# A change to a kernel

A Trainium2 kernel in raw Bass. Each change is traced through the code before it is run; then its result is given, and at the end why.

## The inputs

From the reference program:

~~~python
kernel_name = 'mk_adaln_ffn_d2_seqx_r8_6ee376'
~~~

The reference program's inputs, by name, type and shape:

~~~text
x: float32 [32, 128, 128]
fside_BxS_0: float32 [32, 128]
cond_1024: float32 [32, 128]
L0_cond_coeffs: float32 [3, 3, 3]
L0_ffn_Wg: float32 [128, 8]
L0_ffn_bg: float32 [8]
L0_ffn_W1: float32 [8, 128, 256]
L0_ffn_b1: float32 [8, 256]
L0_ffn_W2: float32 [8, 256, 128]
L0_ffn_b2: float32 [8, 128]
L1_cond_Wx: float32 [128, 128]
L1_cond_Wh: float32 [128, 128]
L1_cond_b: float32 [128]
L1_ffn_ln_scale: float32 [128]
L1_ffn_ln_bias: float32 [128]
L1_ffn_gate_w: float32 [8, 128]
L1_ffn_Wg: float32 [8, 128, 256]
L1_ffn_Wu: float32 [8, 128, 256]
L1_ffn_Wd: float32 [8, 256, 128]
L1_ffn_sWg: float32 [128, 256]
L1_ffn_sWu: float32 [128, 256]
L1_ffn_sWd: float32 [256, 128]
~~~

## The kernel

This version passes the check below. Parts that the changes do not touch are left out, as marked.

~~~python
from contextlib import ExitStack
import concourse.bass as bass
from concourse import mybir
ALU = mybir.AluOpType
ACT = mybir.ActivationFunctionType
F32 = mybir.dt.float32
F32R = mybir.dt.float32r
I32 = mybir.dt.int32
U32 = mybir.dt.uint32
AX_X = mybir.AxisListType.X
P = 128
B, T, D = 32, 128, 128
E, HID, TOPK = 8, 256, 2
NC = HID // P
STEPS = 16
BLK = STEPS * B
TOK = T * B
NB = TOK // BLK
NT = BLK // P
GROUPS = (0,), (1, 2), (3, 4), (5, 6), (7,)
NG, GT = len(GROUPS), max(len(g) for g in GROUPS) * NT
EARLY, POOL_FACTORS = 2, 3
WARM = 5, 8, 12
TEMP = 5.0
EPS0, EPS1, LN_EPS = 1e-9, 1e-5, 1e-5
NEG = -3.0e38
ROW_GATE, ROW_LNS, ROW_LNB, ROW_CB, ROW_H0 = 0, 8, 9, 10, 32
SPLIT = 6
CUT = 2
ALL_SLOTS, FULL_SLOTS = TOPK * TOK // P + E - 1, (32, 40)
assert all(full <= TOPK * blocks * BLK // P - (E - 1) for full, blocks in zip(FULL_SLOTS, (GROUPS[CUT][-1] + 1, SPLIT)))
SLOTS = tuple(n for full in FULL_SLOTS for n in (full, ALL_SLOTS - full))
SEGMENTS = E, 2 * E, E, 2 * E
DONE = tuple(TOPK * blocks * BLK // P + E - 1 for blocks in (GROUPS[CUT][-1] + 1, SPLIT))
FIRST_SLOT = tuple(part * FULL_SLOTS[layer] for layer in range(2) for part in range(2))
SHARED_SLOTS = NT
READ = 4
WIDE = tuple(-(-n // READ) * READ for n in SLOTS)
ROWS_AT_COL, PADS_AT_COL = WIDE, tuple(2 * n for n in WIDE)
LAYER_SLOTS = ALL_SLOTS, ALL_SLOTS
REGION = TOK + P
ROW = D + 2
PAD_ROWS = E * REGION
PAD_DEST = 1.0e6
ROWS_RING, OUT_RING = 18, 12
AHEAD, ACT_LAG, DOWN_LAG = 3, (3, 2), (5, 4)
STATE_RING, SILU_RING, ACT_RING = 4, 3, 4
CONSTS = {}
for _name, _size in (("ident", P), ("tri", P), ("ones", P), ("center", P), ("ramp", E), ("region", E), ("ids", TOK // P * TOPK),
                     ("dest", max(LAYER_SLOTS)), ("full", TOK // P), ("whole", TOK // P), ("upto", 4 * E * E), ("slot", max(WIDE)), ("power", NT), ("pad", ROW)):
    CONSTS[_name] = slice(sum(s.stop - s.start for s in CONSTS.values()),
                          sum(s.stop - s.start for s in CONSTS.values()) + _size)
CONST_COLS = CONSTS["pad"].stop
ROWS_AT, COPY_ROWS_AT, RANKS_AT, LAST_RANKS_AT = 0, (1, 2), 1, 15
PAIR_AT, SILU_AT, DOWN_AT = (((2, 3), (5, 6)), ((8, 9), (11, 12))), (4, 10), ((13, 14), (15, 15))
LOGIT1_AT, ROUTER_TANH_AT = (4, 7), 12
TURN_X1_AT, COPY_X1_AT, XP_AT = 10, 11, (13, 14)
FILL = [{s: 2 for s in range(STEPS) if s not in (TURN_X1_AT, *XP_AT)}, {1: 2}, {1: 2}] + (NB - 4) * [{}] + [{1: 2, 10: 2}]
GAP_FILL = 20
VAR_STEP = 5
ONE_AT = {0: (1,), 1: (4,)}, {0: (2, 3), 1: (5, 6, 7)}
def scatter_step(m):
    return min(2 * STEPS + 3 + 2 * m, STEPS * NB)
POST_AT = {"logits": 3, "one": 4, "two": 5, "gates": 8, "rows": 9, "ranks": 11, "blocks": 14, "slots": 16}
RANKS_ROW = POST_AT["ranks"] + AHEAD - SHARED_SLOTS
SCATTER_AT, PADS_AT = [0] * NT * TOPK + list(range(NT * TOPK, 2 * NT * TOPK)), (20, 32)
LOADED_TOGETHER = range(2, NB, 2)
def load_of(n):
    return n if n < 2 else n - n % 2
def rows_at(q):
    first = q + AHEAD - SHARED_SLOTS
    rows = range(first if q >= SHARED_SLOTS else 0, first + 1) if q >= SHARED_SLOTS - 1 else ()
    return [r for r in rows if r < LAYER_SLOTS[1]]
FIRST_X1_AT, FIRST_TURN_AT = 63, ALL_SLOTS + 1
HELD_ROWS = ALL_SLOTS // ROWS_RING * ROWS_RING + -(-BLK // ROW)
SUM_AT = 61, 64, 67
FIRST_OUT = 2
def b_use(n):
    return 2 * n
def step_col(s):
    return (s % 4) * P + (s // 4) * B
def ring_uses(place, size, count):
    return (count - place + size - 1) // size
def earlier(layer, place, size):
    return ring_uses(place, size, LAYER_SLOTS[0]) if layer else 0
def group_of(n):
    return next((g, blocks.index(n)) for g, blocks in enumerate(GROUPS) if n in blocks)
def tiles_of(layer, n):
    return NT if layer else len(GROUPS[n]) * NT
def tiles_on(layer, q, n):
    return sum(tiles_of(layer, m) for m in range(n) if m % (2 + layer) == q)
class Chain:
    def __init__(self, eng, sem):
        self.eng, self.sem, self.n = eng, sem, 0
    def __call__(self, ins):
        self.n += 1
        ins.then_inc(self.sem, 1)
        self.eng.wait_ge(self.sem, self.n)
def constant_tables():
    import numpy as np
    p, c = np.arange(P)[:, None], np.zeros((P, CONST_COLS), np.float32)
    c[:, CONSTS["ident"]] = np.eye(P)
    c[:, CONSTS["tri"]] = p < np.arange(P)
    c[:, CONSTS["ones"]] = 1.0
    c[:, CONSTS["center"]] = np.eye(P) - 1.0 / D
    c[:, CONSTS["ramp"]] = E - np.arange(E)
    c[:, CONSTS["region"]] = REGION * np.arange(E)
    t, k = np.divmod(np.arange(TOK // P * TOPK), TOPK)
    c[:, CONSTS["ids"]] = t // NT * BLK + p * NT + t % NT + k * TOK
    c[:, CONSTS["dest"]] = TOPK * TOK + P * np.arange(max(LAYER_SLOTS)) + p
    c[:, CONSTS["full"]] = P * np.arange(TOK // P)
    c[:, CONSTS["whole"]] = P * np.arange(TOK // P) + P - 1
    c[:, CONSTS["upto"]] = np.tril(np.ones((2 * E, 2 * E))).reshape(-1)
    c[:, CONSTS["slot"]] = np.arange(max(WIDE))
    c[:, CONSTS["power"]] = -0.5
    c[:, CONSTS["pad"].stop - 1] = PAD_DEST
    return c
def build(nc, consts, x, fside_BxS_0, cond_1024, L0_cond_coeffs, L0_ffn_Wg, L0_ffn_bg, L0_ffn_W1, L0_ffn_b1,
          L0_ffn_W2, L0_ffn_b2, L1_cond_Wx, L1_cond_Wh, L1_cond_b, L1_ffn_ln_scale, L1_ffn_ln_bias,
          L1_ffn_gate_w, L1_ffn_Wg, L1_ffn_Wu, L1_ffn_Wd, L1_ffn_sWg, L1_ffn_sWu, L1_ffn_sWd, out):
    regions = [nc.dram_tensor(f"regions{k}", (PAD_ROWS + P, ROW), F32, kind="Internal").ap() for k in range(2)]
    results = [nc.dram_tensor(f"results{k}", (TOPK * TOK + LAYER_SLOTS[k] * P, D), F32, kind="Internal").ap() for k in range(2)]
    with ExitStack() as ctx:
        def sb(name, shape, dt=F32):
            return ctx.enter_context(nc.sbuf_tensor(name, shape, dt))
        def sem(name):
            return ctx.enter_context(nc.semaphore(name))
        def by_layer(name):
            return [sem(f"{name}{k}") for k in range(2)]
        def by_part(name):
            return [sem(f"{name}{k}") for k in range(4)]
        def carve(buf, *shapes):
            at = 0
            for shape in shapes:
                size = 1
                for s in shape:
                    size *= s
                part, at = buf[:, at:at + size], at + size
                if len(shape) == 2:
                    part = part.rearrange("p (a b) -> p a b", a=shape[0])
                elif len(shape) == 4:
                    part = part.rearrange("p (a b c d) -> p a b c d", a=shape[0], b=shape[1], c=shape[2])
                yield part
        banks = ctx.enter_context(nc.psum_tensor("banks", [P, 8, BLK], F32))
        poly_ps = [banks[:, k, :] for k in (0, 1, 2, 3, 5)]
        turn_x_ps, bank_c, bank_b = banks[:, 6, :], banks[:, 4, :], banks[:, 7, :]
        param_ps, logit_ps = bank_b[:, 2 * P:3 * P], bank_b[:, P:2 * P]
        gate1_ps = banks[:, 3, 0:2 * E]
        pair_ps, acc, rnn_ps = banks[:, 0:2, :], banks[:, 2:4, :], banks[:, 5:7, :]
        up_ps, result_ps = banks[:, 0:2, :], banks[:, 2:4, :]
        turned_ps, act_turned_ps = banks[:, 4:6, :], banks[:, 6:8, :]
        most_ps = bank_b[:, 3 * P:3 * P + E]
        count_ps = banks[:, 0, 0:E], bank_c[:, 2 * P:2 * P + E], turned_ps[:, RANKS_ROW % 2, 2 * P:2 * P + E]
        def rank_ps(layer, n):
            return bank_b if layer == 0 else turned_ps[:, RANKS_ROW % 2, :] if n == NB - 1 else bank_c
        first_w = sb("first_w", [P, E * (3 * HID + D)])
        w1, w2, b1, b2 = (first_w[:, k * E * HID:min(k + 1, 3) * E * HID + k // 3 * E * D] for k in range(4))
        wgu, wd = sb("wgu", [P, E * 2 * HID]), sb("wd", [P, E * HID])
        wgu_hi, wgu_lo = sb("wgu_hi", [P, E * 2 * HID], F32R), sb("wgu_lo", [P, E * 2 * HID], F32R)
        sw_raw = sb("sw_raw", [P, 3 * HID])
        last_logits = sb("last_logits", [P, NT * E])
        wx, wh = sb("wx", [P, P]), sb("wh", [P, P])
        wgate0, gate_b0 = sb("wgate0", [P, E]), sb("gate_b0", [P, E])
        gate_b1, wgate1, wgate1c = sb("gate_b1", [P, E]), sb("wgate1", [P, E]), sb("wgate1c", [P, E])
        prow, pcol, lnb_tile = sb("prow", [P, P]), sb("pcol", [P, P]), sb("lnb_tile", [P, P])
        const_sb = sb("const_sb", [P, CONST_COLS])
        const = {k: const_sb[:, s] for k, s in CONSTS.items()}
        ident = const["ident"]
        coef, xpow = sb("coef", [96, 9]), sb("xpow", [96, D])
        ypow, scond, delta = sb("ypow", [96, 2, T]), sb("scond", [96, 3, T]), sb("delta", [96, B])
        hT, base = sb("hT", [P, (NB + 1) * BLK]), sb("base", [P, NB, BLK])
        parts_buf = sb("parts", [P, NB * TOPK * BLK])
        parts = parts_buf.rearrange("p (n k t) -> p n k t", n=NB, k=TOPK)
        sfac_buf, xT, hrow0 = carve(parts_buf, (3, BLK), (2, BLK), (2, GT, TOPK, ROW))
        sfac = sfac_buf[0:96, :, :]
        stream = sb("stream", [P, 3 * BLK])
        x1T, zt, z = (stream[:, k * BLK:(k + 1) * BLK] for k in range(3))
        hrow1, silu_out, gated, work = carve(first_w, (3, NT, TOPK, ROW), (2, BLK), (2, BLK), (1, 3 * BLK))
        def temporaries(d):
            buf = work[:, 0, :] if d >= 2 else stream[:, :]
            return carve(buf, (SEGMENTS[d], TOK // P), (SEGMENTS[d], SEGMENTS[d]), (WIDE[d], SEGMENTS[d]), (3, WIDE[d]))
        state_hi, state_lo = sb("state_hi", [P, STATE_RING, P], F32R), sb("state_lo", [P, STATE_RING, P], F32R)
        rt = {k: sb("rt_" + k, [P, GT, E]) for k in ("logit", "score", "one1", "d2", "two", "mask", "rank", "pick0", "pick1")}
        rt.update({k: sb("rt_" + k, [P, GT, E + 1]) for k in ("d", "th", "num", "den", "e")})
        rs = {k: sb("rs_" + k, [P, GT]) for k in ("m1", "s1", "s2", "sum", "top", "den", "inv")}
        picks = rt["pick0"], rt["pick1"]
        unused = sb("unused", [P, 1])
        stats, moments = sb("stats", [P, NT, 6]), sb("moments", [P, NT, 2])
        var, rstd = sb("var", [P, NT]), sb("rstd", [P, NT])
        hrows = [hrow0, hrow1]
        ids = const["ids"].rearrange("p (n t k) -> p n t k", n=NB, k=TOPK)
        poss = [[sb(f"pos{k}{q}", [P, (GT, NT)[k], TOPK], U32) for q in range(2 + k)] for k in range(2)]
        pos_f = sb("pos_f", [P, GT, TOPK])
        choices, new_choices = sb("choices", [P, E]), sb("new_choices", [P, E])
        before = [sb(f"before{q}", [P, NT, E]) for q in range(2)]
        over, used, left = sb("over", [P, E]), sb("used", [P, 2 * E + 1]), sb("left", [P, 2 * E])
        counts, ends, blocks = sb("counts", [P, 2 * E]), sb("ends", [P, 2 * E]), sb("blocks", [P, 2 * E])
        early_counts, all_counts = counts[:, 0:E], counts[:, E:2 * E]
        tables = [sb(f"table{k}", [P, PADS_AT_COL[k] + E], I32) for k in range(4)]
        rows = [next(carve(buf, (ROWS_RING, ROW))) for buf in (hT[:, BLK:], wgu)]
        silu_row, act_row, act_col = (sb(name, [P, size, HID]) for name, size in (
            ("silu_row", SILU_RING), ("act_row", ACT_RING), ("act_col", ACT_RING)))
        y_row = sb("y_row", [P, OUT_RING, D])
        y_dest = sb("y_dest", [P, OUT_RING], U32)
        state0 = sb("state0", [P, STATE_RING, P])
        (consts_in, params_in, cond_in, w1_in, w2_in, bias_in, wgu_in, wd_in, shared_in, small_in, rnn_w_in,
         parts0_in, y_out) = [
            sem(s) for s in ("consts_in", "params_in", "cond_in", "w1_in", "w2_in", "bias_in", "wgu_in", "wd_in", "shared_in",
                             "small_in", "rnn_w_in", "parts0_in", "y_out")]
        x_in = [sem(f"x_in{n}") for n in range(NB)]
        (cleared, sfac_ready, params_turned, pcol_copied, pcol_ready, gate1_ready, gate1_taken) = [
            sem(s) for s in ("cleared", "sfac_ready", "params_turned", "pcol_copied", "pcol_ready", "gate1_ready", "gate1_taken")]
        (x_turned, x_copied, poly_ready, poly_taken, z_ready, z_turned, z_copied, logits_ready) = [
            sem(s) for s in ("x_turned", "x_copied", "poly_ready", "poly_taken", "z_ready", "z_turned", "z_copied", "logits_ready")]
        rank_ready, rank_taken = by_layer("rank_ready"), by_layer("rank_taken")
        d_ready, th_ready, chosen_ready, gates_ready, pos_ready = [
            by_layer(s) for s in ("d_ready", "th_ready", "chosen_ready", "gates_ready", "pos_ready")]
        ends_ready, table_ready, pads_done = [by_part(s) for s in ("ends_ready", "table_ready", "pads_done")]
        sums_ready, most_counted, most_taken, counted = [sem(s) for s in ("sums_ready", "most_counted", "most_taken", "counted")]
        count_taken = sem("count_taken")
        scattered = [[[sem(f"scattered{k}{q}{pick}") for pick in range(TOPK)] for q in range(2 + k)] for k in range(2)]
        (x1_ready, x1_turned, x1_copied, rnn_ready, h_done, b_ready, b_free, var_ready, rstd_ready) = [
            sem(s) for s in ("x1_ready", "x1_turned", "x1_copied", "rnn_ready", "h_done", "b_ready", "b_free", "var_ready", "rstd_ready")]
        (pair_ready, silu_done, prod_done, down1_done, base_done, wgu_cast, wgu_split, high_ready, slot_silu) = [
            sem(s) for s in ("pair_ready", "silu_done", "prod_done", "down1_done", "base_done", "wgu_cast", "wgu_split", "high_ready", "slot_silu")]
        biased = sem("biased")
        turned, state_ready, up_ready, slot_act, act_turned, act_copied, result_ready, y_ready = [
            by_layer(s) for s in ("turned", "state_ready", "up_ready", "slot_act", "act_turned", "act_copied", "result_ready", "y_ready")]
        one_added, summed = sem("one_added"), sem("summed")
        rows_in = [sem(f"rows_in{s}") for s in range(ROWS_RING)]
        results_out = [sem(f"results_out{s}") for s in range(OUT_RING)]
        parts1_in = [sem(f"parts1_in{n}") for n in range(NB)]
        dve_chain, scatter_go = sem("dve_chain"), sem("scatter_go")
        def next_blocks(g):
            return GROUPS[g + 1] if g + 1 < NG else ()
        def hcols(n, off=0, size=BLK):
            return bass.ds((n + 1) * BLK + off, size)
        def counted_after(layer, n):
            return layer and {SPLIT - 1: 1, NB - 1: 2}.get(n)
        def table_values(eng, d, at, count, most):
            return nc.values_load_multi_w_load_instructions(
                tables[d][0:1, bass.ds(at, count)], engines=[eng.engine], min_val=0, max_val=most,
                skip_runtime_bounds_check_because="the vector engine clamped the table's values")[1]
        def shared(w, part, c):
            return w[:, part * HID + c * P:part * HID + (c + 1) * P]
        x_quarters = x.rearrange("b (n q r) d -> q b n (r d)", n=NB, q=4)
        y_quarters = out.rearrange("b (n q r) d -> q b n (r d)", n=NB, q=4)
        result_rows = [r[0:TOPK * TOK, :].rearrange("(k n p r) d -> n p k (r d)", k=TOPK, n=NB, r=NT) for r in results]
        block = ctx.enter_context(nc.Block())
        @block.sync
        def _(sp):
            def load_x(first, blocks):
                for q in range(4):
                    sp.dma_start(base[q * B:(q + 1) * B, first:first + blocks, :], x_quarters[q][:, first:first + blocks, :]).then_inc(
                        x_in[first], 16)
            def finish_regions(d):
                sp.wait_ge(ends_ready[d], 1)
                for row in table_values(sp, d, PADS_AT_COL[d], E, PAD_ROWS - P):
                    sp.dma_start(regions[d // 2][bass.ds(row, P), :], const["pad"]).then_inc(pads_done[d], 16)
            def slot_rows(d, middle=lambda: None):
                layer, start = d // 2, FIRST_SLOT[d]
                sp.wait_ge(table_ready[d], 1)
                for j in range(SLOTS[d]):
                    if j % READ == 0:
                        first_rows = table_values(sp, d, ROWS_AT_COL[d] + j, READ, PAD_ROWS)
                    if j == 0:
                        sent_until = (CUT + 1, NG, SPLIT, NB)[d]
                        for q, sent in enumerate(scattered[layer]):
                            for pick in range(TOPK):
                                sp.wait_ge(sent[pick], 16 * tiles_on(layer, q, sent_until))
                        if d % 2:
                            sp.wait_ge(pads_done[d], 16 * (E + 1))
                    r = start + j
                    if r >= ROWS_RING:
                        sp.wait_ge(y_ready[layer], layer * SHARED_SLOTS + r - ROWS_RING + 1)
                    s = r % ROWS_RING
                    sp.dma_start(rows[layer][:, s, :], regions[layer][bass.ds(first_rows[j % READ], P), :]).then_inc(rows_in[s], 16)
                    if j == PADS_AT[layer]:
                        middle()
            def results_landed(layer, count):
                for s in range(OUT_RING):
                    sp.wait_ge(results_out[s], 16 * (earlier(layer, s, OUT_RING) + ring_uses(s, OUT_RING, count)))
            def load_parts(n):
                sp.dma_start(parts[:, n, :, :], result_rows[1][n]).then_inc(parts1_in[n], 16)
            def load_weights():
                sp.dma_start(w1.rearrange("p (e h) -> p e h", e=E), L0_ffn_W1.rearrange("e d h -> d e h")).then_inc(w1_in, 16)
                for c in range(NC):
                    sp.dma_start(w2.rearrange("p (e c d) -> p e c d", c=NC, d=D)[:, :, c, :],
                                  L0_ffn_W2[:, c * P:(c + 1) * P, :].rearrange("e h d -> h e d")).then_inc(w2_in, 16)
                sp.dma_start(b1, L0_ffn_b1.rearrange("e h -> (e h)").partition_broadcast(P)).then_inc(bias_in, 16)
                sp.dma_start(b2, L0_ffn_b2.rearrange("e d -> (e d)").partition_broadcast(P)).then_inc(bias_in, 16)
                sp.dma_start(sw_raw[:, 0:HID], L1_ffn_sWg).then_inc(shared_in, 16)
                sp.dma_start(sw_raw[:, HID:2 * HID], L1_ffn_sWu).then_inc(shared_in, 16)
                sp.dma_start(sw_raw[:, 2 * HID:].rearrange("p (c d) -> p c d", c=NC), L1_ffn_sWd.rearrange("(c h) d -> h c d", c=NC)).then_inc(shared_in, 16)
                wgu_v = wgu.rearrange("p (e g h) -> p e g h", e=E, g=2)
                sp.dma_start(wgu_v[:, :, 0, :], L1_ffn_Wg.rearrange("e d h -> d e h")).then_inc(wgu_in, 16)
                sp.dma_start(wgu_v[:, :, 1, :], L1_ffn_Wu.rearrange("e d h -> d e h")).then_inc(wgu_in, 16)
                for c in range(NC):
                    sp.dma_start(wd.rearrange("p (e c d) -> p e c d", c=NC, d=D)[:, :, c, :],
                                  L1_ffn_Wd[:, c * P:(c + 1) * P, :].rearrange("e h d -> h e d")).then_inc(wd_in, 16)
                sp.dma_start(wx[:, :], L1_cond_Wx).then_inc(rnn_w_in, 16)
                sp.dma_start(wh[:, :], L1_cond_Wh).then_inc(rnn_w_in, 16)
            sp.dma_start(const_sb[:, :], consts).then_inc(consts_in, 16)
            sp.dma_start(xpow[B:, :], fside_BxS_0.unsqueeze(0).to_broadcast([2, B, D])).then_inc(cond_in, 16)
            load_x(0, 1)
            sp.wait_ge(cleared, 1)
            sp.dma_start(prow[ROW_H0:ROW_H0 + B, :], cond_1024).then_inc(params_in, 16)
            sp.dma_start(prow[ROW_GATE:ROW_GATE + E, :], L1_ffn_gate_w).then_inc(params_in, 16)
            for row, v in ((ROW_LNS, L1_ffn_ln_scale), (ROW_LNB, L1_ffn_ln_bias), (ROW_CB, L1_cond_b)):
                sp.dma_start(prow[row:row + 1, :], v.rearrange("(o d) -> o d", o=1)).then_inc(params_in, 16)
            sp.dma_start(wgate0[:, :], L0_ffn_Wg).then_inc(small_in, 16)
            sp.dma_start(gate_b0[:, :], L0_ffn_bg.rearrange("(o e) -> o e", o=1).partition_broadcast(P).squeeze(1)).then_inc(small_in, 16)
            load_x(1, 1)
            for first in LOADED_TOGETHER:
                load_x(first, 2)
            load_weights()
            sp.wait_ge(consts_in, 16)
            for layer, d in ((0, 1), (1, 3)):
                sp.dma_start(regions[layer][PAD_ROWS:PAD_ROWS + P, :], const["pad"]).then_inc(pads_done[d], 16)
            slot_rows(0, lambda: finish_regions(1))
            slot_rows(1)
            for n in range(NB):
                if n == 0:
                    results_landed(0, DONE[0])
                elif n == GROUPS[CUT][-1] + 1:
                    results_landed(0, LAYER_SLOTS[0])
                if n:
                    sp.wait_ge(parts0_in, 16 * n)
                sp.dma_start(parts[:, n, :, :], result_rows[0][n]).then_inc(parts0_in, 16)
            sp.wait_ge(wgu_split, E)
            slot_rows(2, lambda: finish_regions(3))
            slot_rows(3)
            results_landed(1, DONE[1])
            for n in range(SPLIT):
                load_parts(n)
            for n in range(FIRST_OUT):
                sp.wait_ge(summed, n + 1)
                for q in range(4):
                    sp.dma_start(y_quarters[q][:, n, :], base[q * B:(q + 1) * B, n, :]).then_inc(y_out, 16)
            results_landed(1, LAYER_SLOTS[1])
            for n in range(SPLIT, NB):
                load_parts(n)
            for n in range(FIRST_OUT, NB):
                sp.wait_ge(summed, n + 1)
                for q in (2, 3):
                    sp.dma_start(y_quarters[q][:, n, :], base[q * B:(q + 1) * B, n, :]).then_inc(y_out, 16)
            sp.wait_ge(y_out, NB * 4 * 16)
        @block.gpsimd
        def _(pool):
            pool.memset(prow[:, :], 0.0).then_inc(cleared, 1)
            def factor(n, c):
                pool.wait_ge(poly_ready, 3 * n - c)
                src = scond[:, c, n * STEPS:(n + 1) * STEPS].rearrange("p (q r) -> p r q", q=4)
                pool.tensor_tensor(
                    sfac[:, c, :].rearrange("p (r q b) -> p r q b", r=4, q=4),
                    src.unsqueeze(3).to_broadcast([96, 4, 4, B]),
                    delta[:, :].unsqueeze(1).unsqueeze(1).to_broadcast([96, 4, 4, B]),
                    ALU.mult).then_inc(sfac_ready, 1)
            def send(layer, n, t, k):
                ring = 2 + layer
                q = n % ring
                sent = tiles_on(layer, q, n) + t
                if layer and t:
                    pool.wait_ge(scattered[layer][q][k], 16 * sent)
                pool.indirect_dma_start(regions[layer], bass.IndirectOffsetOnAxis(ap=poss[layer][q][:, t, k:k + 1], axis=0),
                                        hrows[layer][:, q, t, k, :], None).then_inc(scattered[layer][q][k], 16)
            def scatter0(g):
                pool.wait_ge(z_copied, GROUPS[g][-1] + 1)
                pool.wait_ge(pos_ready[0], g + 1)
                pool.sem_inc(scatter_go, 1)
                for t in range(tiles_of(0, g)):
                    for k in range(TOPK):
                        send(0, g, t, k)
            def scatter1(m):
                n, i = divmod(m, NT * TOPK)
                if i == 0:
                    pool.wait_ge(b_free, b_use(n) + 1)
                    pool.wait_ge(pos_ready[1], n + 1)
                    pool.sem_inc(scatter_go, 1)
                if n < SPLIT:
                    pool.wait_ge(h_done, scatter_step(m) + 1)
                send(1, n, *divmod(i, TOPK))
            def inv_std(n):
                pool.wait_ge(var_ready, n + 1)
                pool.tensor_tensor(rstd[:, :], var[:, :], const["power"], ALU.pow).then_inc(rstd_ready, 1)
            def send_result(layer, r):
                s = r % OUT_RING
                pool.wait_ge(y_ready[layer], layer * SHARED_SLOTS + r + 1)
                pool.indirect_dma_start(results[layer], bass.IndirectOffsetOnAxis(ap=y_dest[:, s:s + 1], axis=0),
                                        y_row[:, s, :], None).then_inc(results_out[s], 16)
            pool.wait_ge(sfac_ready, 3)
            for n in range(1, POOL_FACTORS):
                for c in (2, 1, 0):
                    factor(n, c)
            for g in range(NG):
                scatter0(g)
            for r in range(LAYER_SLOTS[0]):
                send_result(0, r)
            m = 0
            for i in range(1, NB):
                inv_std(i - 1)
                while m < SPLIT * NT * TOPK and scatter_step(m) < STEPS * (i + 1) + VAR_STEP:
                    scatter1(m)
                    m += 1
            inv_std(NB - 1)
            for r in range(LAYER_SLOTS[1]):
                for i, at in enumerate(SCATTER_AT):
                    if at == r:
                        scatter1(SPLIT * NT * TOPK + i)
                send_result(1, r)
        @block.scalar
        def _(act):
            act.dma_start(ypow[:, 0, :], cond_1024.unsqueeze(0).to_broadcast([3, B, T])).then_inc(cond_in, 16)
            act.dma_start(coef[:, :], L0_cond_coeffs.rearrange("a b c -> a (b c)").unsqueeze(1).to_broadcast([3, B, 9])).then_inc(cond_in, 16)
            def load_tables(function):
                nc.scalar.activation(unused[:, :], pcol[:, 0:1], function)
            def copy_x(n):
                act.wait_ge(x_turned, n + 1)
                if n >= 2:
                    act.wait_ge(z_ready, n - 1)
                nc.scalar.copy(xT[:, n % 2, :], turn_x_ps).then_inc(x_copied, 1)
            def copy_z(n):
                g, part = group_of(n)
                act.wait_ge(z_turned, n + 1)
                if g >= 2 and part == 0:
                    for pick in range(TOPK):
                        act.wait_ge(scattered[0][g % 2][pick], 16 * tiles_on(0, g % 2, g))
                src, dst = bank_c.rearrange("p (t d) -> p t d", t=NT), hrow0[:, g % 2, part * NT:(part + 1) * NT, :, :]
                nc.scalar.copy(dst[:, :, :, D + 1:D + 2].squeeze(3), ids[:, n, :, :])
                for k in range(TOPK):
                    ins = nc.scalar.copy(hrow0[:, g % 2, part * NT:(part + 1) * NT, k, 0:D], src)
                ins.then_inc(z_copied, 1)
            def router_tanh(layer, n):
                act.wait_ge(d_ready[layer], n + 1)
                part = slice(0, tiles_of(layer, n))
                nc.scalar.activation(rt["th"][:, part, :], rt["d"][:, part, :], ACT.Tanh,
                                     scale=0.5 / (TEMP if layer == 0 else 1.0)).then_inc(th_ready[layer], 1)
            def cast_wgu(e):
                cols_e = slice(e * 2 * HID, (e + 1) * 2 * HID)
                nc.scalar.copy(wgu_hi[:, cols_e], wgu[:, cols_e]).then_inc(wgu_cast, 1)
            def copy_turned0(j):
                act.wait_ge(turned[0], j + 1)
                if j >= STATE_RING:
                    act.wait_ge(up_ready[0], j - STATE_RING + 1)
                nc.scalar.copy(state0[:, j % STATE_RING, :], turned_ps[:, j % 2, 0:P]).then_inc(state_ready[0], 1)
            def gelu(j):
                act.wait_ge(biased, j + 1)
                if j >= ACT_RING:
                    act.wait_ge(act_turned[0], j - ACT_RING + 1)
                nc.scalar.activation(act_row[:, j % ACT_RING, :], silu_row[:, j % SILU_RING, :], ACT.Gelu).then_inc(slot_act[0], 1)
            def copy_act(layer, j):
                act.wait_ge(act_turned[layer], j + 1)
                if j >= ACT_RING:
                    act.wait_ge(result_ready[layer], j - ACT_RING + 1)
                nc.scalar.copy(act_col[:, j % ACT_RING, :], act_turned_ps[:, j % 2, 0:HID]).then_inc(act_copied[layer], 1)
            def slots0():
                lag, count = ACT_LAG[0], LAYER_SLOTS[0]
                for j in range(AHEAD):
                    copy_turned0(j)
                for j in range(count + lag - 1):
                    if j + AHEAD < count:
                        copy_turned0(j + AHEAD)
                    if j >= lag:
                        copy_act(0, j - lag)
                    if j < count:
                        gelu(j)
                copy_x1(0)
                copy_act(0, count - 1)
            def tanh_step(n, p, s):
                act.wait_ge(rnn_ready, STEPS * n + s + 1)
                nc.scalar.activation(hT[:, hcols(n, step_col(s), B)], rnn_ps[:, p, step_col(s):step_col(s) + B],
                                     ACT.Tanh, bias=pcol[:, ROW_CB:ROW_CB + 1]).then_inc(h_done, 1)
            def copy_x1(n):
                act.wait_ge(x1_turned, n + 1)
                nc.scalar.copy(x1T, bank_c).then_inc(x1_copied, 1)
            def copy_rows(n, p, k):
                if k == 0:
                    act.wait_ge(b_ready, b_use(n) + 1)
                    if n >= 3:
                        for pick in range(TOPK):
                            act.wait_ge(scattered[1][n % 3][pick], 16 * NT * (n // 3))
                ins = nc.scalar.copy(hrow1[:, n % 3, :, k, 0:D], bank_b.rearrange("p (t d) -> p t d", t=NT))
                if k == TOPK - 1:
                    ins.then_inc(b_free, 1)
            def silu(n, c):
                w = NC * n + c
                act.wait_ge(pair_ready, 2 * w + 1)
                if n:
                    act.wait_ge(prod_done, w - 1)
                nc.scalar.activation(silu_out[:, c, :], pair_ps[:, 0, :], ACT.Silu).then_inc(silu_done, 1)
            def stream_body(i, p):
                post, ahead = i > 0, i + 1 < NB
                for s in range(STEPS):
                    tanh_step(i, p, s)
                    if post:
                        if s in COPY_ROWS_AT:
                            copy_rows(i - 1, 1 - p, COPY_ROWS_AT.index(s))
                        if s in SILU_AT:
                            silu(i - 1, SILU_AT.index(s))
                        if s == ROUTER_TANH_AT:
                            router_tanh(1, i - 1)
                    if ahead and s == COPY_X1_AT:
                        copy_x1(i + 1)
            def copy_logits(n):
                act.wait_ge(b_ready, b_use(n) + 2)
                nc.scalar.copy(last_logits[:, :], bank_b[:, 0:NT * E]).then_inc(b_free, 1)
            def round_turned(r):
                act.wait_ge(turned[1], r + 1)
                if r == 0:
                    act.wait_ge(wgu_split, E)
                if r >= STATE_RING:
                    act.wait_ge(up_ready[1], SHARED_SLOTS + r - STATE_RING + 1)
                nc.scalar.copy(state_hi[:, r % STATE_RING, :], turned_ps[:, r % 2, 0:P]).then_inc(high_ready, 1)
            def slot_silu_of(q):
                act.wait_ge(up_ready[1], q + 1)
                if q >= SILU_RING:
                    act.wait_ge(slot_act[1], q - SILU_RING + 1)
                nc.scalar.activation(silu_row[:, q % SILU_RING, :], up_ps[:, q % 2, 0:HID], ACT.Silu).then_inc(slot_silu, 1)
            def slots1():
                last, lag, count = NB - 1, ACT_LAG[1], SHARED_SLOTS + LAYER_SLOTS[1]
                for k in range(TOPK):
                    copy_rows(last, last % 2, k)
                for q in range(count):
                    slot_silu_of(q)
                    if q == 1:
                        copy_logits(last)
                    if q >= lag:
                        copy_act(1, q - lag)
                    for r in rows_at(q):
                        round_turned(r)
                    if q == POST_AT["two"]:
                        router_tanh(1, last)
                for q in range(count - lag, count):
# ... lines 534 to 571 left out
        def _(dve):
            link = Chain(dve, dve_chain)
            def per_tile(v, n):
                return v[:, 0:n].unsqueeze(2).to_broadcast([P, n, E])
            def per_expert(v, n):
                return v[:, :].unsqueeze(1).to_broadcast([P, n, E])
            def factor(n, c):
                if n:
                    dve.wait_ge(sfac_ready, 3 * n)
                    dve.wait_ge(poly_ready, 3 * n - c)
                src = scond[:, c, n * STEPS:(n + 1) * STEPS].rearrange("p (q r) -> p r q", q=4)
                dve.tensor_tensor(
                    sfac[:, c, :].rearrange("p (r q b) -> p r q b", r=4, q=4),
                    src.unsqueeze(3).to_broadcast([96, 4, 4, B]),
                    delta[:, :].unsqueeze(1).unsqueeze(1).to_broadcast([96, 4, 4, B]),
                    ALU.mult).then_inc(sfac_ready, 1)
            def factors(n):
                for c in (2, 1, 0):
                    factor(n, c)
# ... lines 591 to 606 left out
            def params_taken():
                dve.wait_ge(pcol_copied, 1)
                dve.tensor_copy(hT[:, step_col(STEPS - 1):step_col(STEPS - 1) + B], pcol[:, ROW_H0:ROW_H0 + B]).then_inc(h_done, 1)
                dve.tensor_scalar(wgate1[:, :], pcol[:, ROW_GATE:ROW_GATE + E], pcol[:, ROW_LNS:ROW_LNS + 1], None, ALU.mult)
                dve.tensor_scalar(lnb_tile[:, :], const["ones"], pcol[:, ROW_LNB:ROW_LNB + 1], None, ALU.mult).then_inc(pcol_ready, 1)
            def logits0(g):
                dve.wait_ge(logits_ready, GROUPS[g][-1] + 1)
                tiles = tiles_of(0, g)
                link(dve.tensor_tensor(rt["logit"][:, 0:tiles, :], logit_ps[:, 0:tiles * E].rearrange("p (t e) -> p t e", e=E),
                                       per_expert(gate_b0, tiles), ALU.add))
            def variance1(n, p):
                dve.wait_ge(b_free, b_use(n) + 1)
                for t in range(NT):
                    ins = dve.bn_stats(stats[:, t, :], hrow1[:, n % 3, t, 0, 0:D])
                link(ins)
                for t in range(NT):
                    ins = dve.bn_aggr(moments[:, t, :], stats[:, t, :])
                link(ins)
                dve.tensor_scalar(var[:, :], moments[:, :, 1:2].squeeze(2), LN_EPS, None, ALU.add).then_inc(var_ready, 1)
# ... lines 626 to 667 left out
            def choose(layer, n):
                choose_one(layer, n)
                choose_two(layer, n)
# ... lines 671 to 696 left out
            def gates(layer, n, q):
                gate_values(layer, n)
                gate_rows(layer, n, q)
            def positions(layer, n, q):
                tiles = tiles_of(layer, n)
                rank = rt["rank"][:, 0:tiles, :]
                dve.wait_ge(rank_ready[layer], n + 1)
                if layer == 0 and n == CUT + 1:
                    dve.wait_ge(most_counted, 1)
                dve.tensor_tensor(rank, rank_ps(layer, n)[:, 0:tiles * E].rearrange("p (t e) -> p t e", e=E),
# ... lines 707 to 716 left out
                link(ins)
                if layer == 0 and n < NG - 1:
                    ins = dve.tensor_tensor(choices[:, :], choices[:, :], new_choices[:, :], ALU.add)
                    if n == CUT:
# ... lines 721 to 725 left out
            def find_ends(d):
                if d == 1:
                    dve.wait_ge(counted, 1)
                    link(dve.tensor_copy(all_counts, count_ps[0]))
                link(dve.tensor_tensor(ends[:, 0:E], all_counts, const["region"], ALU.add))
                dve.tensor_copy(tables[d][:, PADS_AT_COL[d]:], ends[:, 0:E]).then_inc(ends_ready[d], 1)
                dve.wait_ge(ends_ready[d], 1)
            def sum_up_to(d, tiles):
                n = SEGMENTS[d]
                _, upto_v, _, _ = temporaries(d)
                upto = const["upto"].rearrange("p (a b) -> p a b", a=2 * E)[:, 0:n, 0:n]
                link(dve.tensor_tensor(upto_v[:, :, :], tiles.unsqueeze(1).to_broadcast([P, n, n]), upto, ALU.mult))
                link(dve.tensor_reduce(ends[:, 0:n], upto_v[:, :, :], AX_X, ALU.add))
            def count_tiles(d, some_counts, threshold):
                n = SEGMENTS[d]
                filled, _, _, _ = temporaries(d)
                link(dve.tensor_tensor(filled[:, :, :], some_counts.unsqueeze(2).to_broadcast([P, n, TOK // P]),
                                       const[threshold].unsqueeze(1).to_broadcast([P, n, TOK // P]), ALU.is_gt))
                link(dve.tensor_reduce(blocks[:, 0:n], filled[:, :, :], AX_X, ALU.add))
# ... lines 745 to 761 left out
            def sum_table(d):
                by_slot = [P, WIDE[d], SEGMENTS[d]]
                _, _, passed, per_slot = temporaries(d)
                slot_e, _, starts = (per_slot[:, k, :] for k in range(3))
                slot = const["slot"][:, 0:WIDE[d]]
                link(dve.tensor_tensor(passed[:, :, :], slot.unsqueeze(2).to_broadcast(by_slot),
                                       ends[:, 0:SEGMENTS[d]].unsqueeze(1).to_broadcast(by_slot), ALU.is_ge))
                link(dve.tensor_reduce(slot_e, passed[:, :, :], AX_X, ALU.add))
                link(dve.tensor_tensor(passed[:, :, :], passed[:, :, :], blocks[:, 0:SEGMENTS[d]].unsqueeze(1).to_broadcast(by_slot), ALU.mult))
                link(dve.tensor_reduce(starts, passed[:, :, :], AX_X, ALU.add))
# ... lines 772 to 787 left out
            def make_table(d):
                sum_table(d)
                write_table(d)
            def add_bias(j, e):
                dve.wait_ge(up_ready[0], j + 1)
                if j >= SILU_RING:
                    dve.wait_ge(slot_act[0], j - SILU_RING + 1)
                dve.tensor_tensor(silu_row[:, j % SILU_RING, :], up_ps[:, j % 2, 0:HID], b1[:, bass.ds(e * HID, HID)], ALU.add).then_inc(biased, 1)
            def gate_result(layer, r, e=None):
                s, q = r % OUT_RING, layer * SHARED_SLOTS + r
                dve.wait_ge(result_ready[layer], q + 1)
                if r >= OUT_RING:
                    dve.wait_ge(results_out[s], 16 * (earlier(layer, s, OUT_RING) + r // OUT_RING))
                row, y = rows[layer][:, r % ROWS_RING, :], y_row[:, s, :]
                gate, result = row[:, D:D + 1], result_ps[:, q % 2, 0:D]
                if layer == 0:
                    link(dve.tensor_tensor(y, result, b2[:, bass.ds(e * D, D)], ALU.add))
                    result = y
                dve.tensor_tensor(y_dest[:, s:s + 1], row[:, D + 1:D + 2], const["dest"][:, r:r + 1], ALU.min)
                dve.tensor_scalar(y, result, gate, None, ALU.mult).then_inc(y_ready[layer], 1)
# ... lines 808 to 825 left out
            def add_one(n):
                dve.wait_ge(x_in[load_of(n)], 4 * 16)
                dve.wait_ge(parts0_in, 16 * (n + 1))
                dve.tensor_tensor(parts[:, n, 0, :], base[:, n, :], parts[:, n, 0, :], ALU.add).then_inc(one_added, 1)
            def sum_x1(n):
                dve.wait_ge(one_added, n + 1)
                dve.tensor_tensor(base[:, n, :], parts[:, n, 0, :], parts[:, n, 1, :], ALU.add).then_inc(x1_ready, 1)
            def multiply(n, c):
                w = NC * n + c
                dve.wait_ge(silu_done, w + 1)
                dve.wait_ge(pair_ready, 2 * w + 2)
                if n:
                    dve.wait_ge(down1_done, w - 1)
                dve.tensor_tensor(gated[:, c, :], silu_out[:, c, :], pair_ps[:, 1, :], ALU.mult).then_inc(prod_done, 1)
            def add_shared(n, p):
                dve.wait_ge(down1_done, NC * (n + 1))
                dve.wait_ge(x1_ready, n + 1)
                block_rows = base[:, bass.ds(n, 1), :].squeeze(1)
                dve.tensor_tensor(block_rows, acc[:, p, :], block_rows, ALU.add).then_inc(base_done, 1)
# ... lines 845 to 870 left out
            def split_wgu():
                for e in range(E):
                    dve.wait_ge(wgu_cast, e + 1)
                    cols_e = slice(e * 2 * HID, (e + 1) * 2 * HID)
                    dve.tensor_tensor(wgu_lo[:, cols_e], wgu[:, cols_e], wgu_hi[:, cols_e].bitcast(F32), ALU.subtract).then_inc(wgu_split, 1)
            def split_turned(r):
                dve.wait_ge(high_ready, r + 1)
                if r >= STATE_RING:
                    dve.wait_ge(up_ready[1], SHARED_SLOTS + r - STATE_RING + 1)
                dve.tensor_tensor(state_lo[:, r % STATE_RING, :], turned_ps[:, r % 2, 0:P], state_hi[:, r % STATE_RING, :].bitcast(F32),
                                  ALU.subtract).then_inc(state_ready[1], 1)
            def multiply_slot(q):
                dve.wait_ge(slot_silu, q + 1)
                if q >= ACT_RING:
                    dve.wait_ge(act_turned[1], q - ACT_RING + 1)
                dve.tensor_tensor(act_row[:, q % ACT_RING, :], silu_row[:, q % SILU_RING, :], up_ps[:, q % 2, HID:2 * HID],
                                  ALU.mult).then_inc(slot_act[1], 1)
            def add_shared_slot(q):
                dve.wait_ge(result_ready[1], q + 1)
                tile = base[:, NB - 1, q * P:(q + 1) * P]
                dve.tensor_tensor(tile, result_ps[:, q % 2, 0:D], tile, ALU.add).then_inc(y_ready[1], 1)
            def finish(q):
                if q < SHARED_SLOTS:
                    add_shared_slot(q)
                else:
                    gate_result(1, q - SHARED_SLOTS)
                    if q - SHARED_SLOTS in SUM_AT:
                        add_parts(SUM_AT.index(q - SHARED_SLOTS))
# ... lines 899 to 931 left out
            def add_parts(n):
                dve.wait_ge(parts1_in[n], 16)
                link(dve.tensor_tensor(base[:, n, :], base[:, n, :], parts[:, n, 0, :], ALU.add))
                dve.tensor_tensor(base[:, n, :], base[:, n, :], parts[:, n, 1, :], ALU.add).then_inc(summed, 1)
# ... lines 936 to 992 left out
        def _(pe):
            def mm(dst, w, v, start=True, stop=True, **kw):
                return nc.tensor.matmul(dst, w, v, start=start, stop=stop, **kw)
            def turn(bank, tiles, ready):
                for t, tile in enumerate(tiles):
                    ins = nc.tensor.transpose(bank[:, t * P:(t + 1) * P], tile, ident)
                ins.then_inc(ready, 1)
            def turn_x(n):
                pe.wait_ge(x_in[load_of(n)], 4 * 16)
                if n:
                    pe.wait_ge(x_copied, n)
                turn(turn_x_ps, [base[:, n, t * P:(t + 1) * P] for t in range(NT)], x_turned)
            def polynomial(n):
                for c in (2, 1, 0):
                    pe.wait_ge(sfac_ready, 3 * n + 3 - c)
                    k = 3 * n + 2 - c
                    if k >= len(poly_ps):
                        last, power = divmod(k - len(poly_ps), 3)
                        pe.wait_ge(*((z_ready, last + 1) if power == 2 else (poly_taken, 2 * last + power + 1)))
                    mm(poly_ps[k % len(poly_ps)], xpow[:, :], sfac[:, c, :]).then_inc(poly_ready, 1)
            def rows_and_logits(n):
# ... lines 1014 to 1017 left out
                g, part = group_of(n)
                if g and part == 0:
                    pe.wait_ge(d_ready[0], g)
                    pe.wait_ge(rank_taken[0], g)
# ... lines 1022 to 1051 left out
            def count_most():
                pe.wait_ge(sums_ready, 1)
                mm(most_ps, const["ones"], choices[:, :]).then_inc(most_counted, 1)
            def count0():
                for t in range(tiles_of(0, NG - 1)):
                    mm(count_ps[0], const["ones"], rt["mask"][:, t, :], start=(t == 0), stop=False, skip_group_check=True)
                mm(count_ps[0], const["ones"], choices[:, :], start=False, skip_group_check=True).then_inc(counted, 1)
            def turn_rows(layer, r):
                s = r % ROWS_RING
                pe.wait_ge(rows_in[s], 16 * (earlier(layer, s, ROWS_RING) + r // ROWS_RING + 1))
                if r >= 2:
                    pe.wait_ge(state_ready[layer], r - 1)
                elif layer:
                    pe.wait_ge(rank_taken[1], NB - 1)
                if layer and r == RANKS_ROW:
                    pe.wait_ge(rank_taken[1], NB)
                    pe.wait_ge(count_taken, 2)
                nc.tensor.transpose(turned_ps[:, r % 2, 0:P], rows[layer][:, s, 0:D], ident).then_inc(turned[layer], 1)
            def hidden_slot(j, e):
                pe.wait_ge(state_ready[0], j + 1)
                if j >= 2:
                    pe.wait_ge(biased, j - 1)
                mm(up_ps[:, j % 2, 0:HID], state0[:, j % STATE_RING, :], w1[:, bass.ds(e * HID, HID)]).then_inc(up_ready[0], 1)
            def gate_and_up(q, e):
                pe.wait_ge(slot_act[1], q - 1)
                r = q - SHARED_SLOTS
                s = r % STATE_RING
                pe.wait_ge(state_ready[1], r + 1)
                expert = bass.ds(e * 2 * HID, 2 * HID)
                mm(up_ps[:, q % 2, :], state_hi[:, s, :], wgu_hi[:, expert], stop=False)
                mm(up_ps[:, q % 2, :], state_hi[:, s, :], wgu_lo[:, expert], start=False, stop=False)
                mm(up_ps[:, q % 2, :], state_lo[:, s, :], wgu_hi[:, expert], start=False).then_inc(up_ready[1], 1)
            def shared_gate_and_up(q):
                if q >= 2:
                    pe.wait_ge(slot_act[1], q - 1)
                else:
                    pe.wait_ge(prod_done, NC * (NB - 1))
                mm(up_ps[:, q % 2, :], hT[:, hcols(NB - 1, q * P, P)], sw_raw[:, 0:2 * HID]).then_inc(up_ready[1], 1)
            def turn_act(layer, j):
                pe.wait_ge(slot_act[layer], j + 1)
                if j >= 2:
                    pe.wait_ge(act_copied[layer], j - 1)
                elif layer and j == 1:
                    pe.wait_ge(b_free, b_use(NB))
                turn(act_turned_ps[:, j % 2, :], [act_row[:, j % ACT_RING, c * P:(c + 1) * P] for c in range(NC)], act_turned[layer])
            def slot_down(layer, j, w, at):
                pe.wait_ge(act_copied[layer], j + 1)
                if j >= 2:
                    pe.wait_ge(y_ready[layer], j - 1)
                elif layer:
                    pe.wait_ge(base_done, NB - 1)
                for c in range(NC):
                    ins = mm(result_ps[:, j % 2, 0:D], act_col[:, j % ACT_RING, c * P:(c + 1) * P],
                             w[:, bass.ds(at + c * P, P)], start=(c == 0), stop=(c == NC - 1))
                ins.then_inc(result_ready[layer], 1)
# ... lines 1107 to 1162 left out
            def turn_back(n):
                pe.wait_ge(x1_ready, n + 1)
                if n:
                    pe.wait_ge(x1_copied, n)
                if n >= 3:
                    pe.wait_ge(rank_taken[1], n - 2)
                turn(bank_c, [base[:, n, t * P:(t + 1) * P] for t in range(NT)], x1_turned)
            def rnn_input(n, p, k):
                if k == 0:
                    pe.wait_ge(x1_copied, n + 1)
                    if n >= 2:
                        pe.wait_ge(h_done, STEPS * (n - 1) + 1)
                cols = slice(k * BLK // 2, (k + 1) * BLK // 2)
                mm(rnn_ps[:, p, cols], wx[:, :], x1T[:, cols], start=(k == 0), stop=False, skip_group_check=True)
            def rnn_step(n, p, s):
                pe.wait_ge(h_done, STEPS * n + s + 1)
                prev = hT[:, hcols(n, step_col(s - 1), B)] if s else hT[:, hcols(n - 1, step_col(STEPS - 1), B)]
                mm(rnn_ps[:, p, step_col(s):step_col(s) + B], wh[:, :], prev, start=False, stop=True,
                   skip_group_check=True).then_inc(rnn_ready, 1)
            def state_rows(n):
                pe.wait_ge(h_done, STEPS * (n + 1) + 1)
                if n:
                    pe.wait_ge(b_free, b_use(n))
                turn(bank_b, [hT[:, hcols(n, t * P, P)] for t in range(NT)], b_ready)
            def logits1(n, tiles):
                if tiles[0] == 0:
                    pe.wait_ge(b_free, b_use(n) + 1)
                for t in tiles:
                    ins = mm(bank_b[:, t * E:(t + 1) * E], hT[:, hcols(n, t * P, P)], wgate1c[:, :])
                if tiles[-1] == NT - 1:
                    ins.then_inc(b_ready, 1)
            def pair(n, c, part, k):
                w = NC * n + c
                if k == 0 and w:
                    pe.wait_ge((silu_done, prod_done)[part], w)
                off = k * BLK // 2
                ins = mm(pair_ps[:, part, off:off + BLK // 2], shared(sw_raw, part, c), hT[:, hcols(n, off, BLK // 2)])
                if k:
                    ins.then_inc(pair_ready, 1)
            def down1(n, p, c, tiles):
                w = NC * n + c
                if c == 0 and tiles[0] == 0 and n >= 2:
                    pe.wait_ge(base_done, n - 1)
                pe.wait_ge(prod_done, w + 1)
                for t in tiles:
                    tile = slice(t * P, (t + 1) * P)
                    ins = mm(acc[:, p, tile], gated[:, c, tile], shared(sw_raw, 2, c), start=(c == 0 and t == 0),
                             stop=(c == NC - 1), skip_group_check=True)
                if tiles[-1] == NT - 1:
                    ins.then_inc(down1_done, 1)
            def keep_warm(units=0):
                if units > 0:
                    pe.wait_ge(silu_done, units)
                mm(pair_ps[:, 0, :], wgu_hi[:, 0:P], wgu_hi[:, 0:2 * HID])
            def stream_body(i, p):
                post, ahead = i > 0, i + 1 < NB
                for s in range(STEPS):
                    rnn_step(i, p, s)
                    for _ in range(FILL[i].get(s, 0)):
                        if ahead:
                            keep_warm(NC * (i - 1) + sum(s > at for at in SILU_AT))
                        else:
                            mm(rnn_ps[:, 1 - p, :], wgu_hi[:, 0:P], wgu_hi[:, 0:2 * HID])
                    if post and s == ROWS_AT:
                        state_rows(i - 1)
                    if 2 <= i <= SPLIT and s == RANKS_AT:
                        ranks1(i - 2)
                    if post:
# ... lines 1231 to 1241 left out
                    if ahead:
                        if s == TURN_X1_AT:
                            turn_back(i + 1)
                        if s in XP_AT:
                            rnn_input(i + 1, 1 - p, XP_AT.index(s))
                    if i >= SPLIT and s == LAST_RANKS_AT:
                        ranks1(i - 1)
            pe.wait_ge(consts_in, 16)
# ... lines 1250 to 1262 left out
            for g in range(NG):
                nexts = next_blocks(g)
                late = g <= 1
                if not late:
                    for n in nexts[:1]:
                        turn_x(n)
# ... lines 1269 to 1310 left out
INPUTS = ("x", "fside_BxS_0", "cond_1024", "L0_cond_coeffs", "L0_ffn_Wg", "L0_ffn_bg", "L0_ffn_W1", "L0_ffn_b1",
          "L0_ffn_W2", "L0_ffn_b2", "L1_cond_Wx", "L1_cond_Wh", "L1_cond_b", "L1_ffn_ln_scale", "L1_ffn_ln_bias",
          "L1_ffn_gate_w", "L1_ffn_Wg", "L1_ffn_Wu", "L1_ffn_Wd", "L1_ffn_sWg", "L1_ffn_sWu", "L1_ffn_sWd")
def kernel(**inputs):
# ... lines 1315 to 1319 left out
    for name, a in [("consts", constant_tables())] + [(n, np.ascontiguousarray(inputs[n])) for n in INPUTS]:
        arrays[f"in_{name}"] = a
        args.append(nc.dram_tensor(f"in_{name}", a.shape, mybir.dt.from_np(a.dtype), kind="ExternalInput").ap())
    out = nc.dram_tensor("out", (B, T, D), F32, kind="ExternalOutput").ap()
# ... lines 1324 to 1327 left out
~~~

## The check

Each version is built for the chip and then run in the instruction-level simulator with its race detector on. The run must end, and the outputs must be finite and agree with the reference within bounds. A version can fail by a data race, a semaphore race, a deadlock, NaN or inf, wrong values, a read of memory that it has not written, or a refusal by the build. The simulator fills memory that was never written with NaN and refuses most reads of bytes that still belong to an earlier tile. The race detector takes semaphore waits and drains, with what follows from them, as order. Queue order serves between TensorE's matmuls and transposes, except in the row-tile case below; on another engine it does not order a compute instruction's write after an earlier compute instruction's read, whatever the distance. It also counts as data races, when nothing orders them, two engines on one PSUM bank and 32-partition quadrant, reads included; two matmuls from different row tiles of one tiling mode into one bank and quadrant; and two Pool instructions in which different Q7 cores both read or both write the same 16 partitions, the cores being counted from each operand's start partition. A wait on an engine's compute instruction covers its earlier compute instructions. Most reads of SBUF or PSUM bytes last written under another tensor's name are refused, padding included.

## Change 1, to the kernel above

~~~diff
--- before.py
+++ after.py
@@ -55,7 +55,7 @@
 PAIR_AT, SILU_AT, DOWN_AT = (((2, 3), (5, 6)), ((8, 9), (11, 12))), (4, 10), ((13, 14), (15, 15))
 LOGIT1_AT, ROUTER_TANH_AT = (4, 7), 12
 TURN_X1_AT, COPY_X1_AT, XP_AT = 10, 11, (13, 14)
-FILL = [{s: 2 for s in range(STEPS) if s not in (TURN_X1_AT, *XP_AT)}, {1: 2}, {1: 2}] + (NB - 4) * [{}] + [{1: 2, 10: 2}]
+FILL = [{s: 2 for s in range(STEPS) if s not in (TURN_X1_AT, *XP_AT)}, {1: 2, 4: 1, 7: 1}] + (NB - 3) * [{1: 1, 4: 1}] + [{1: 2, 4: 1, 7: 1, 10: 2}]
 GAP_FILL = 20
 VAR_STEP = 5
 ONE_AT = {0: (1,), 1: (4,)}, {0: (2, 3), 1: (5, 6, 7)}
~~~

### Trace

1. The diff has one hunk, the `FILL` table. It alters how many filler matmuls the PE issues in each step of `stream_body`.
   - Entry 0 is unchanged.
   - Entry 1 gains `4: 1, 7: 1`.
   - Entries 2 to 6 become `{1: 1, 4: 1}`.
   - Entry 7 gains `4: 1, 7: 1` beside 1 and 10.
   - Touched for `ahead` blocks: bank 0 through `pair_ps[:, 0, :]`, `wgu_hi`, and a wait on `silu_done`. For block 7: `rnn_ps[:, 1 - p, :]`, banks 5 or 6.

2. Is the list still long enough? `NB = 4096 / 512 = 8`. Before it was 1+1+1+4+1 = 8; now it is 2 + 5 + 1 = 8. `FILL[i]` is valid for i = 0..7, and entry 7 is the non-ahead one.

3. Step 1 of blocks 2 to 6. The call is `keep_warm(NC * (i - 1) + sum(s > at for at in SILU_AT))` with `SILU_AT = (4, 10)`. At i = 2, s = 1 it waits for `silu_done >= 2`, so both silu reads of block 0 are complete. Block 1's first pair into bank 0 comes later, at s = 2 if `PAIR_AT` is followed. One filler instead of two (block 2), or instead of none (3 to 6), overwrites only consumed data. Closed by that wait.

4. Step 7 of block 1. The count is 0 + 1 = 1, so the PE waits for `silu_done >= 1`. The ACT emits `silu(0, 0)` at s = 4, ahead of `tanh_step` 5. `rnn_step(1, p, 7)` needs `h_done >= 24`, the tanh of step 6, which follows that silu in the ACT stream. The wait is satisfiable, so no deadlock arises. The next bank 0 user is chunk 1 at s = 8, after the filler on the PE. This place is sound.

5. Step 4 of block 1: does bank 0 hold something live? The lines that call `pair` are left out; `PAIR_AT = (((2, 3), (5, 6)), ((8, 9), (11, 12)))` gives the steps, and the waits agree with it: `silu` waits `pair_ready >= 2 * w + 1`, `multiply` waits `2 * w + 2`. So chunk 0 gate halves enter `pair_ps[:, 0, :]` at s = 2 and 3, the second raising `pair_ready` to 1. The up halves go to bank 1 at s = 5 and 6.
   The filler at s = 4 has `sum(4 > 4, 4 > 10) = 0`, so `units = 0` and `if units > 0` skips any wait. It then runs `mm(pair_ps[:, 0, :], wgu_hi[:, 0:P], wgu_hi[:, 0:2 * HID])` with `start=True`, replacing all 512 columns.

6. Has the ACT already read the gate? On the ACT at s = 4, `tanh_step(1, p, 4)` comes first and waits `rnn_ready >= 16 + 4 + 1 = 21`; that increment is on the matmul of `rnn_step(1, p, 4)`. Only then comes `silu(0, 0)`, reading `pair_ps[:, 0, :]`. The PE issues the filler directly after that same rnn matmul. Its last wait is `h_done >= 21`, tanh step 3, which lies before the silu. Thus no wait places the filler after the silu. Nor does any wait place the silu after the filler: `pair_ready` 1 and `rnn_ready` 21 are both raised by earlier matmuls, and the filler increments nothing. PE write and ACT read of bank 0, all quadrants, are unordered. The Trainium skill's PSUM page states that such an overlap raises a collision, with reads returning wrong data.

7. Does a middle block escape? At i = 4, s = 4 the count is `2 * 3 + 0 = 6`. `silu_done` 6 covers blocks 0 to 2; the pending read is `silu(3, 0)`, which makes it 7. The same unordered pair recurs in blocks 1 to 6. The comparison `s > at` counts a silu only from the step after it.

8. Block 7, steps 4 and 7. The target is `rnn_ps[:, 1 - p, :]`, block 6's bank. `rnn_step(7, p, 0)` already required `h_done >= 113`, every tanh of block 6, and block 7 requests no `rnn_input` for a next block. Nothing live is overwritten there.

9. Values. The filler is likely to land before the silu, since the tanh stands between; the silu would then take a product of `wgu_hi` with itself as block 0's gate, and the shared expert's sum would be wrong. That follows from the same missing order. The race is certain on every schedule, so it ranks first: PE filler at s = 4 of block 1 against `silu(0, 0)` on bank 0. The forecast is a data race, wrong values being its consequence.

Verdict before the run: it fails with a data race (chance of passing: 3 in 100).

### Result

The version failed with a data race.

~~~text
PsumBankConflict: PSUM bank conflict (core 0): Activation READ(banks) and the earlier PE WRITE(banks) both use PSUM bank 0, partitions 0-31, and nothing orders them: the earlier instruction is PE instruction #705 and engine Activation is only synchronized with PE instructions through #704.
Prior Instruction I-11275 :  PE Matmult out=[dt.float32@banks_set:[[4096, 128], [1, 512]]] in=[dt.float32r@wgu_hi_set:[[4096, 128], [1, 512]], dt.float32r@wgu_hi_set:[[4096, 128], [1, 128]]] start_tensor_calc=True stop_tensor_calc=True tile_size=(128, 128) tile_position=(0, 0) 
Current Instruction I-3367 : ACT Activation wait:S[pair_ready]>=1 out=[dt.float32@first_w_set+3120:[[7168, 128], [1, 512]]] in=[dt.float32@banks_set:[[4096, 128], [1, 512]], 0, 1, 0] func=ActivationFunctionType.Silu  update:S[silu_done]++1
~~~

## Trying a fix

Steps 5 to 7 found this: PE #705 is the filler at step 4, Activation's `pair_ready` wait reaches only #704, and bank 0 conflicts. The filler needs that step's `silu_done` count; `s >= at` supplies it in blocks 1 to 6 and keeps every added filler.

~~~diff
--- before.py
+++ after.py
@@ -1221,5 +1221,5 @@
                     for _ in range(FILL[i].get(s, 0)):
                         if ahead:
-                            keep_warm(NC * (i - 1) + sum(s > at for at in SILU_AT))
+                            keep_warm(NC * (i - 1) + sum(s >= at for at in SILU_AT))
                         else:
                             mm(rnn_ps[:, 1 - p, :], wgu_hi[:, 0:P], wgu_hi[:, 0:2 * HID])
~~~

At step 4 the PE now waits for `silu_done >= 2 * (i - 1) + 1`, so the filler follows the read. That silu needs `rnn_step` 4, the gate pair of steps 2 and 3 and an earlier product, all apparently independent of later PE work, so no cycle is expected. Block 0 still has no positive count; steps 1 and 7 keep theirs. The remaining risk is the left-out vector order behind `prod_done`, or another bank user in left-out lines. Chance of passing: 92 in 100.

The patched version passed the check.

The run confirms that no race, deadlock or wrong value remains (no chip ran it). The patch cures the fault and keeps each added filler; given up is the overlap of the step 4 filler, and of the PE work behind it, with that step's silu. One reading is wrong: "`pair_ready` wait reaches only #704". The gate half of step 3 raises `pair_ready`; #704 is likely the `rnn_step` matmul, reached through `rnn_ready`. The try rested in part on left-out lines: the `pair` calls and the vector order behind `prod_done`.

## Why change 1 failed

The rule that decides the case is that two engines on one PSUM bank and quadrant need an order between them; it is in the check's rules and on the Trainium skill's PSUM page.

Before the change the table itself protected these lines: the `ahead` fillers of blocks 1 and 2 stood at step 1, before that block's pairs, with `silu_done` covering the earlier ones, so the strict `s > at` was never tested at a silu's own step. On a chip, a filler landing first would destroy the gate (not run).

The trace in hindsight. The forecast of the trace was right, and step 6 decided it. Step 5 rested on left-out `pair` calls, placed through `PAIR_AT`; the message's `pair_ready` wait supports it. The recurrence in the later blocks (step 7) and the wrong values (step 9) were not run apart. The patched version still has the step 4 fillers in blocks 1 to 6 and passes, because their count now includes the pending silu.

To carry over. When a filler matmul is added to a PSUM bank that another engine reads, check at its exact step whether its wait count includes the pending reader; here `s > at` leaves out the silu of the same step.
